# A change to a kernel

A Trainium2 kernel in raw Bass for eight cores. Each change is traced through the code before it is run; then its result is given, and at the end why.

## The inputs

The reference program's inputs, by name, type and shape, before any split over the cores:

~~~text
L0_attn_a_x: float32 [4, 4096, 1024]
L0_attn_a_W1: float32 [1024, 1024]
L0_attn_a_b1: float32 [1024]
L0_attn_a_W2: float32 [1024, 16]
L0_attn_a_b2: float32 [16]
L0_attn_a_W3: float32 [1024, 16]
L0_attn_a_b3: float32 [16]
L0_attn_a_Wl1: float32 [1024, 128]
L0_attn_a_bl1: float32 [128]
L0_attn_a_Wl2: float32 [128, 1024]
L0_attn_a_bl2: float32 [1024]
L0_attn_a_Wf1: float32 [2048, 128]
L0_attn_a_bf1: float32 [128]
L0_attn_a_Wf2: float32 [128, 1024]
L0_attn_a_bf2: float32 [1024]
L0_attn_a_state_init: float32 [1, 1024, 16]
L0_attn_a_A: float32 [1024, 16]
L0_attn_b_in_proj_weight: float32 [3072, 1024]
L0_attn_b_in_proj_bias: float32 [3072]
L0_attn_b_gamma: float32 [1, 1, 3072]
L0_attn_b_linear_alpha: float32 [1, 1, 1024]
L0_attn_b_linear_gamma: float32 [1, 1, 1024]
L0_attn_b_out_proj_weight: float32 [1024, 1024]
L0_attn_b_out_proj_bias: float32 [1024]
L0_ffn_gate_w: float32 [8, 1024]
L0_ffn_w1: float32 [8, 1024, 1024]
L0_ffn_b1: float32 [8, 1024]
L0_ffn_w2: float32 [8, 1024, 1024]
L0_ffn_b2: float32 [8, 1024]
L0_ffn_w3: float32 [8, 1024, 1024]
L0_ffn_b3: float32 [8, 1024]
L0_ffn_sw1: float32 [2048, 1024]
L0_ffn_sw2: float32 [2048, 1024]
L0_ffn_sw3: float32 [1024, 2048]
~~~

## The kernel

This version passes the check below. Parts that the changes do not touch are left out, as marked.

~~~python
import numpy as np
import ml_dtypes
import concourse.bass as bass
import concourse.mybir as mybir
from concourse.bass_utils import run_bass_kernel_spmd
from contextlib import ExitStack
F32 = mybir.dt.float32
BF16 = mybir.dt.bfloat16
U32 = mybir.dt.uint32
AF = mybir.ActivationFunctionType
ALU = mybir.AluOpType
AX = mybir.AxisListType
# ... lines 13 to 20 left out
TILE = 256
SLOTS = 23
# ... lines 23 to 28 left out
O_LN = O_CB + 1024
S0 = O_LN + 896
# ... lines 31 to 38 left out
class Sig:
    def __init__(self, ctx, nc, name, values, step=1):
        self.sem = ctx.enter_context(nc.semaphore(name))
        self.step = step
        self.n = 0
        self.values = values.setdefault(name, {})
    def inc(self, inst, *key):
        inst.then_inc(self.sem, self.step)
        self.n += self.step
        if key:
            self.values[key] = self.n
    def mark(self, *key):
        self.values[key] = self.n
    def of(self, *key):
        return self.values.get(key, 1)
def build_once(values):
    nc = bass.Bass("TRN2", target_bir_lowering=False, dynamic_dma_scratch_size=SCRATCH)
    dr = {}
    def din(name, shape, dtype=F32):
        dr[name] = nc.dram_tensor(name, list(shape), dtype, kind="ExternalInput")
    def dtmp(name, shape, dtype):
        dr[name] = nc.dram_tensor(name, list(shape), dtype, kind="Internal")
    din("x_tok", (TPC, D))
    din("c_f32", (128, C_IN)); din("c_b16", (128, 512), BF16)
    din("c_sel", (16, 2048), BF16)
    din("aWk", (128, 9216)); din("aWf", (128, 4352))
    din("bW", (128, 32768)); din("bG", (4, 1024)); din("bA", (1, 1024)); din("bB", (32, 128)); din("bBg", (32, 128))
    din("fW1", (1024, 8192)); din("fW2", (1024, 8192)); din("fW3", (1024, 8192)); din("fSw", (768, 8192))
    din("fB23", (128, 128))
    dtmp("w1b", (1024, 8192), BF16); dtmp("w2b", (1024, 8192), BF16); dtmp("w3b", (1024, 8192), BF16)
    dtmp("swb", (768, 8192), BF16); dtmp("wab", (128, 32768), BF16)
    din("dgd", (1024, 1280))
    dtmp("cmat", (16, 2048), BF16); dtmp("b23b", (24, 2048), BF16); dtmp("bqb", (3, 4096), BF16)
    dtmp("xsd", (SLOTS * TILE, D), BF16); dtmp("yd", (SLOTS * TILE, D), F32)
    out_tok = nc.dram_tensor("out_tok", [TPC, D], F32, kind="ExternalOutput")
    with ExitStack() as ctx:
        at = nc.alloc_sbuf_tensor_at
        X = at("X", [128, 16384], F32, offset=O_X)
# ... lines 77 to 79 left out
        AK = at("AK", [128, 9216], BF16, offset=S0)
        XTB = at("XTB", [128, 16384], BF16, offset=S0 + 18432)
        H2 = at("H2", [128, 2048], BF16, offset=S0 + 51200)
        SB = at("SB", [128, 2048], F32, offset=S0 + 55296)
        C16 = at("C16", [16, 2048], BF16, offset=S0 + 63488)
        SEL = at("SEL", [16, 2048], BF16, offset=S0 + 67584)
        P = S0 + 71680
        CBT = at("CBT", [128, 10240], BF16, offset=P)
        DEL = [at(f"DEL{i}", [128, 1024], F32, offset=P + 20480 + 4096 * i) for i in range(2)]
        T1 = at("T1", [128, 1024], F32, offset=P + 28672)
# ... lines 90 to 96 stand in the diff
        A_XT = [at(f"A_XT{i}", [128, 4096], BF16, offset=P + 18944 + 8192 * i) for i in range(2)]
        A_HL = at("A_HL", [128, 512], BF16, offset=P + 35328)
        A_LIF = at("A_LIF", [128, 4096], BF16, offset=P + 47104)
        A_BM = at("A_BM", [16, 512], F32, offset=P + 55296)
        A_BC = at("A_BC", [16, 512], F32, offset=P + 67584)
        ONE32 = at("ONE32", [128, 128], F32, offset=P + 57344)
        BI = at("BI", [128, 512], F32, offset=P + 57856)
        BIS = [at(f"BIS{i}", [128, 128], BF16, offset=P + 59904 + 256 * i) for i in range(6)]
        WFB = [at(f"WFB{i}", [128, 1024], F32, offset=P + 36864 + 4096 * i) for i in range(2)]
        WOB = [at(f"WOB{i}", [128, 1024], BF16, offset=P + 45056 + 28672 * i) for i in range(2)]
        WSC = at("WSC", [128, 1024], F32, offset=P + 69632)
        FWR = [at(f"FWR{i}", [128, 8192], BF16, offset=S0 + 16384 * i) for i in range(4)]
        XNT = at("XNT", [128, 16384], BF16, offset=S0 + 65536)
        G = S0 + 98304
# ... lines 111 to 128 left out
        BWQ = at("BWQ", [128, 24576], BF16, offset=S0)
        BWO = at("BWO", [128, 8192], BF16, offset=S0 + 49152)
        B_XT = at("B_XT", [128, 4096], BF16, offset=S0 + 65536)
        QKV = [at(f"QKV{i}", [128, 11264], BF16, offset=S0 + 73728 + 22528 * i) for i in range(2)]
        Q = S0 + 118784
# ... lines 134 to 140 left out
        PS = [ctx.enter_context(nc.psum_tensor(f"psum{i}", [128, 1024], F32)) for i in range(4)]
# ... lines 142 to 145 left out
        te = Sig(ctx, nc, "tensor_results", values)
        ve = Sig(ctx, nc, "vector_results", values)
        ac = Sig(ctx, nc, "scalar_results", values)
        po = Sig(ctx, nc, "pool_results", values)
        ld_c = Sig(ctx, nc, "constants_loaded", values, 16)
        ld_sel = Sig(ctx, nc, "selectors_loaded", values, 16)
        ld_x = [Sig(ctx, nc, f"x{j}_loaded", values, 16) for j in range(4)]
        ld_af = Sig(ctx, nc, "first_weights_a_loaded", values, 16)
        ld_a2 = Sig(ctx, nc, "weights_a_f2_loaded", values, 16)
        ld_a1 = Sig(ctx, nc, "weights_a_1_loaded", values, 16)
        ld_al = Sig(ctx, nc, "alpha_loaded", values, 16)
        ld_g = Sig(ctx, nc, "scales_b_loaded", values, 16)
        ld_bi = Sig(ctx, nc, "bias_rows_loaded", values, 16)
# ... lines 159 to 165 stand in the diff
        pre = [Sig(ctx, nc, f"weights_cast{i}", values, 16) for i in range(3)]
        ld_fw = [Sig(ctx, nc, f"expert_weights{i}_loaded", values, 16) for i in range(4)]
        ld_sw = [Sig(ctx, nc, f"shared_weights{i}_loaded", values, 16) for i in range(4)]
        ld_b23 = Sig(ctx, nc, "expert_biases_loaded", values, 16)
        st_xs = [Sig(ctx, nc, f"rows{i}_dispatched", values, 16) for i in range(8)]
        ld_xs = [Sig(ctx, nc, f"slot_rows{i}_loaded", values, 16) for i in range(2)]
        st_y = [Sig(ctx, nc, f"slot_results{i}_stored", values, 16) for i in range(2)]
        ld_yg = [Sig(ctx, nc, f"results{i}_gathered", values, 16) for i in range(4)]
        ld_bw = Sig(ctx, nc, "weights_b_loaded", values, 16)
        st_o = Sig(ctx, nc, "output_stored", values, 16)
        def stage_end(e, sig, k):
            if sig is not None:
                sig.mark("end", k)
            for s in (te, ve, ac, po):
# ... lines 180 to 193 left out
        def norm_vector(e, L, tiles):
# ... lines 195 to 210 left out
            ve.inc(e.tensor_scalar(y.bitcast(U32), w.bitcast(U32), -1.0, 1597463007.0, ALU.mult, ALU.add))
            for _ in range(3):
                e.wait_ge(ve.sem, ve.n)
                ve.inc(e.tensor_tensor(w, y, y, ALU.mult))
                e.wait_ge(ve.sem, ve.n)
                ve.inc(e.tensor_tensor(w, w, v, ALU.mult))
                e.wait_ge(ve.sem, ve.n)
                ve.inc(e.tensor_scalar(w, w, -0.5, 1.5, ALU.mult, ALU.add))
                e.wait_ge(ve.sem, ve.n)
                ve.inc(e.tensor_tensor(y, y, w, ALU.mult), "rstd", L)
# ... lines 221 to 225 left out
        def fold_sync(e):
            def load(u):
                t = FOLDS[u]
                if u > 1:
                    e.wait_ge(po.sem, po.of("fold", u - 2))
                elif u == 1:
                    e.wait_ge(po.sem, po.of("value_scale"))
                ld_wf[u % 2].inc(e.dma_start(out=WFB[u % 2][:, :], in_=dr["bW"][:, t * 1024:(t + 1) * 1024]), u)
            def scales(r):
                ld_g.inc(e.dma_start(out=WSC[:, :], in_=bass.AP(dr["bG"], r * 1024, [[0, 128], [1, 1024]])), r)
            ld_al.inc(e.dma_start(out=WFB[1][:, :], in_=bass.AP(dr["bA"], 0, [[0, 128], [1, 1024]])), "all")
# ... lines 237 to 239 left out
            for u in range(32):
                e.wait_ge(po.sem, po.of("fold", u))
                st_wf[u % 2].inc(e.dma_start(out=dr["wab"][:, FOLDS[u] * 1024:(FOLDS[u] + 1) * 1024], in_=WOB[u % 2][:, :]), u)
# ... lines 243 to 246 left out
        def fold_gpsimd(e, u):
            if u == 0:
                e.wait_ge(ld_g.sem, ld_g.of(2))
                e.wait_ge(ld_al.sem, ld_al.of("all"))
                po.inc(e.tensor_tensor(WSC[:, :], WSC[:, :], WFB[1][:, :], ALU.mult), "value_scale")
                e.wait_ge(po.sem, po.of("value_scale"))
            elif u % 8 == 0:
                e.wait_ge(ld_g.sem, ld_g.of((0, 1, 3)[u // 8 - 1]))
                if u == 8:
                    po.inc(e.tensor_scalar_mul(WSC[:, :], WSC[:, :], 0.125), "query_scale")
                    e.wait_ge(po.sem, po.of("query_scale"))
            e.wait_ge(ld_wf[u % 2].sem, ld_wf[u % 2].of(u))
            if u > 1:
                e.wait_ge(st_wf[u % 2].sem, st_wf[u % 2].of(u - 2))
            po.inc(e.tensor_tensor(WOB[u % 2][:, :], WFB[u % 2][:, :], WSC[:, :], ALU.mult), "fold", u)
        def a1_sync(e):
            for j in range(4):
                src = bass.AP(dr["x_tok"], j * 128 * 1024, [[1024, 128], [512 * 1024, 4], [1, 1024]])
                ld_x[j].inc(e.dma_start(out=X[:, j * 4096:(j + 1) * 4096].rearrange("p (a b) -> p a b", b=1024),
                                        in_=src), "x")
                if j == 0:
                    ld_c.inc(e.dma_start(out=CBF[:, :], in_=dr["c_b16"][:, :]))
                    ld_c.inc(e.dma_start(out=CF[:, 0:C_IN], in_=dr["c_f32"][:, :]), "all")
            ld_sel.inc(e.dma_start(out=SEL[:, :], in_=dr["c_sel"][:, :]), "all")
            ld_bi.inc(e.dma_start(out=BI[0:32, 0:128], in_=dr["bB"][:, :]))
            ld_bi.inc(e.dma_start(out=BI[0:32, 128:256], in_=dr["bBg"][:, :]))
            ld_bi.inc(e.dma_start(out=BI[:, 256:384], in_=dr["fB23"][:, :]), "all")
            fold_sync(e)
            e.wait_ge(ve.sem, ve.of("bias_rows", 3))
            for h in range(3):
                st_bi.inc(e.dma_start(out=bass.AP(dr["bqb"], h * 4096, [[128, 32], [1, 128]]), in_=BIS[h][0:32, :]))
            for h in range(3):
                st_bi.inc(e.dma_start(out=bass.AP(dr["b23b"], h * 8 * 2048, [[128, 128], [1, 128]]),
                                      in_=BIS[3 + h][:, :]), "all" if h == 2 else h)
        def broadcast_c(e, h, i):
            src = bass.AP(dr["cmat"], POOL_N[i] * 2048 + h * 1024, [[0, 128], [1, 1024]])
            ld_cb[i].inc(e.dma_start(out=CBT[:, i * 1024:(i + 1) * 1024], in_=src), h)
        def cast_block(e, b):
            if b < 3 or b >= 27:
                r = b if b < 3 else b - 24
                src, dst = dr["fSw"][r * 128:(r + 1) * 128, :], dr["swb"][r * 128:(r + 1) * 128, :]
            else:
                ex, m = (b - 3) // 3, (b - 3) % 3
                rows = slice(ex * 128, (ex + 1) * 128)
                src, dst = dr[("fW1", "fW3", "fW2")[m]][rows, :], dr[("w1b", "w3b", "w2b")[m]][rows, :]
            pre[0 if b < 3 else 1 if b < 27 else 2].inc(e.dma_start(out=dst.rearrange("p (a b) -> p a b", b=1024),
                                in_=src.rearrange("p (a b) -> p a b", b=1024)), b)
        def a1_gpsimd(e):
            ld_af.inc(e.dma_start(out=AFW[:, :].rearrange("p (a b) -> p a b", b=1088),
                                  in_=dr["aWf"][:, :].rearrange("p (a b) -> p a b", b=1088)), "all")
            ld_a2.inc(e.dma_start(out=AK[:, 0:1024], in_=dr["aWk"][:, 0:1024]), "all")
# ... lines 298 to 310 stand in the diff
                e.wait_ge(st_wf[b].sem, st_wf[b].of(30 + b))
        def a1_tensor(e):
            def transposes(j):
                for s in range(4):
                    i = 4 * j + s
                    e.wait_ge(ve.sem, ve.of("a_xn", i))
                    if i > 1:
                        e.wait_ge(ac.sem, ac.of("a_xt", i - 2))
                    for dc in range(NCK):
                        m = e.transpose(bank16(i % 2)[:, dc * 128:(dc + 1) * 128],
# ... lines 321 to 355 left out
                                start=True, stop=True), "wf2", j, mc)
            def narrow(j, name):
                if name == "w3":
                    e.wait_ge(ac.sem, ac.of("bm", j))
                elif j > 0:
                    e.wait_ge(ac.sem, ac.of("sb", j - 1))
                for k in range(NCK):
                    e.wait_ge(ve.sem, ve.of("xtb", j, k))
                    m = e.matmul(bank(7)[0:16, :], af(name, k * 16, 16), XTB[:, k * 2048 + j * 512:k * 2048 + (j + 1) * 512],
                                 start=(k == 0), stop=(k == 7))
# ... lines 366 to 372 stand in the diff
            e.wait_ge(ld_af.sem, ld_af.of("all"))
            wl1(0)
            for mc in range(NCK):
                wl2(0, mc)
            transposes(1)
            wf1(0)
            e.wait_ge(ld_a2.sem, ld_a2.of("all"))
            for j in range(4):
                wf2(j, 0)
                wf2(j, 1)
                if j < 3:
                    wl1(j + 1)
                if j > 0:
                    bcsum(j - 1)
# ... lines 387 to 397 left out
            bcsum(3)
        def a1_scalar(e):
# ... lines 400 to 410 left out
            def lift(j):
                if j > 0:
                    e.wait_ge(te.sem, te.of("wf1", j - 1))
                for mc in range(NCK):
                    e.wait_ge(te.sem, te.of("wl2", j, mc))
                    ac.inc(e.activation(A_LIF[:, mc * 512:(mc + 1) * 512], bank(3 + mc % 2), AF.Tanh,
                                        bias=cf(C_BL2 + mc)), "lif", j, mc)
            def hidden(j):
                e.wait_ge(te.sem, te.of("wf1", j))
                ac.inc(e.activation(H2[:, j * 512:(j + 1) * 512], bank(2), AF.Relu, bias=cf(C_BF1)), "hf", j)
# ... lines 421 to 427 stand in the diff
                ac.inc(e.activation(C16[:, j * 512:(j + 1) * 512], bank(7)[0:16, :], AF.Identity,
                                    bias=CF[0:16, C_B23 + 1:C_B23 + 2]), "cm", j)
                if j % 2 == 1:
                    h = j // 2
                    e.wait_ge(ac.sem, ac.of("cm", j))
                    st_c[h].inc(e.dma_start(out=dr["cmat"][:, h * 1024:(h + 1) * 1024],
                                            in_=C16[:, h * 1024:(h + 1) * 1024]), h)
            def sums(j):
                e.wait_ge(te.sem, te.of("bcsum", j))
                ac.inc(e.copy(SB[:, j * 512:(j + 1) * 512], bank(7)), "sb", j)
            e.wait_ge(ld_c.sem, ld_c.of("all"))
# ... lines 439 to 443 left out
            for j in range(4):
                if j < 3:
                    hidden_low(j + 1)
                if j > 0:
                    sums(j - 1)
                if j < 3:
                    lift(j + 1)
                rows_b(j)
                if j < 3:
                    hidden(j + 1)
                if j < 2:
                    evict(j + 2)
# ... lines 456 to 462 stand in the diff
                norm_vector(e, ("a", j), range(4 * j, 4 * j + 4))
                e.wait_ge(ve.sem, ve.of("rstd", ("a", j)))
                for i in range(4 * j, 4 * j + 4):
                    if i >= 8:
                        e.wait_ge(te.sem, te.of("a_tr", i - 8))
                    ve.inc(e.tensor_scalar(A_XN[i % 8][:, :], xt_(i), mean(i), rstd(i), ALU.subtract, ALU.mult),
                           "a_xn", i)
            def bias_rows():
                e.wait_ge(ld_bi.sem, ld_bi.of("all"))
                ve.inc(e.tensor_tensor(BI[0:32, 0:128], BI[0:32, 0:128], BI[0:32, 128:256], ALU.mult))
# ... lines 473 to 490 left out
            e.wait_ge(ld_c.sem, ld_c.of("all"))
            ve.inc(e.tensor_scalar_min(cf(C_AM, 128), cf(C_A, 128), 0.0))
            ve.inc(e.tensor_scalar(cf(C_NAP, 128), cf(C_A, 128), 0.0, -1.0, ALU.max, ALU.mult))
            norm(1)
            norm(2)
            for j in range(4):
                for mc in range(NCK):
                    e.wait_ge(te.sem, te.of("wf2", j, mc))
                    ve.inc(e.tensor_scalar_add(XTB[:, mc * 2048 + j * 512:mc * 2048 + (j + 1) * 512],
# ... lines 500 to 505 stand in the diff
        def a2_tensor(e):
            def z(k):
                h, dc = k // NCK, k % NCK
                if k > 1:
                    e.wait_ge(ve.sem, ve.of("mid", 16 * (k - 1) - 1))
                for j in range(2):
                    for kc in range(NCK):
                        o = kc * 2048 + h * 1024 + j * 512
                        m = e.matmul(zp(k)[:, j * 512:(j + 1) * 512], ak("w1", kc * 1024 + dc * 128, 128),
# ... lines 515 to 530 left out
            def spread(k, i):
                q = 16 * k + DVE_N[i]
                h, n = q // 128, q % 16
                for j in range(2):
                    m = e.matmul(PS[2][:, j * 512:(j + 1) * 512], SEL[:, n * 128:(n + 1) * 128],
                                 C16[:, h * 1024 + j * 512:h * 1024 + (j + 1) * 512], start=True, stop=True)
# ... lines 537 to 542 left out
            e.wait_ge(ld_sel.sem, ld_sel.of("all"))
            e.wait_ge(ld_a1.sem, ld_a1.of("all"))
# ... lines 545 to 547 left out
            for k in range(16):
                if k > 0:
                    e.wait_ge(ve.sem, ve.of("oc", k - 1))
                for n in range(N16):
                    q = 16 * k + n
                    if n in POOL_N:
# ... lines 554 to 556 left out
                        e.wait_ge(po.sem, po.of("p", q))
# ... lines 558 to 577 left out
        def a2_scalar(e):
            def delta(k):
                e.wait_ge(ve.sem, ve.of("rz", k))
                ac.inc(e.activation(OT[:, :], OT[:, :], AF.Exp, bias=cf(C_AB1 + k % NCK)))
                e.wait_ge(ac.sem, ac.n)
                ac.inc(e.activation(OT[:, :], OT[:, :], AF.Ln, bias=1.0), "ln1p", k)
            def exp1(q):
                k, n = q // 16, q % 16
                if n == 0:
                    e.wait_ge(po.sem, po.of("del", k))
                if q >= RING_A:
# ... lines 589 to 599 stand in the diff
            for q in range(256):
                if q + 2 < 256:
                    exp1(q + 2)
                e.wait_ge(ve.sem, ve.of("mid", q))
# ... lines 604 to 611 stand in the diff
                e.wait_ge(te.sem, te.of("z", k))
                if k > 1:
                    e.wait_ge(ac.sem, ac.of("e1", 16 * (k - 1) - 1))
                    e.wait_ge(ve.sem, ve.of("delp", k - 2))
                    e.wait_ge(te.sem, te.of("turn", k - 2))
                ve.inc(e.tensor_scalar(DEL[k % 2][:, :], zp(k)[:, :], cf(C_AB1 + dc), 0.0, ALU.add, ALU.max), "r", k)
                e.wait_ge(ve.sem, ve.of("r", k))
                ve.inc(e.scalar_tensor_tensor(OT[:, :], DEL[k % 2][:, :], -2.0, zp(k)[:, :], ALU.mult, ALU.add), "rz", k)
            def delta_copy(k):
                e.wait_ge(po.sem, po.of("del", k))
                e.wait_ge(ve.sem, ve.of("rz", k))
                ve.inc(e.tensor_copy(zp(k)[:, :], DEL[k % 2][:, :]), "delp", k)
            def first_term(k):
                dc = k % NCK
                e.wait_ge(po.sem, po.of("del", k))
# ... lines 627 to 629 left out
                ve.inc(e.scalar_tensor_tensor(T1[:, :], PS[2][:, :], cf(C_BF2 + dc), DEL[k % 2][:, :],
                                              ALU.add, ALU.mult), "t1", k)
            def mid(q):
# ... lines 633 to 638 left out
                ve.inc(e.scalar_tensor_tensor(r[:, :], zp(k)[:, :], cf(c), r[:, :], ALU.mult, ALU.subtract),
                       "mid", q)
            def copy_out(k):
# ... lines 642 to 644 left out
                if k < 15:
                    e.wait_ge(po.sem, po.of("del", k + 1))
                e.wait_ge(po.sem, po.of("t1", k))
# ... lines 648 to 658 left out
            for q in range(256):
# ... lines 660 to 662 left out
                if n in DVE_N:
# ... lines 664 to 666 left out
                    ve.inc(e.scalar_tensor_tensor(r[:, :], r[:, :], cf(C_ST + (k % NCK) * 16 + n), PS[2][:, :],
                                                  ALU.mult, ALU.mult), "p", q)
# ... lines 669 to 679 left out
        def a2_gpsimd(e):
            def delta(k):
                e.wait_ge(ve.sem, ve.of("rz", k))
                e.wait_ge(ac.sem, ac.of("ln1p", k))
                po.inc(e.tensor_tensor(DEL[k % 2][:, :], DEL[k % 2][:, :], OT[:, :], ALU.add), "del", k)
            def first_term(k):
                h = k // NCK
                e.wait_ge(ve.sem, ve.of("t1", k))
                po.inc(e.tensor_tensor(T1[:, :], T1[:, :], SB[:, h * 1024:(h + 1) * 1024], ALU.mult), "t1", k)
# ... lines 689 to 691 left out
            for q in range(256):
                k, n = q // 16, q % 16
                r = RING[q % RING_A]
                if n in POOL_N:
# ... lines 696 to 699 left out
                    po.inc(e.tensor_tensor(r[:, :], r[:, :], CBT[:, i * 1024:(i + 1) * 1024], ALU.mult), "p", q)
# ... lines 701 to 707 left out
            for i in range(2):
                pre[i].mark("all")
        def a2_sync(e):
            def load_diagonals(k):
                if k > 1:
                    e.wait_ge(te.sem, te.of("acc", 16 * (k - 1) - 1))
                dc = k % NCK
                ld_dg[k % 2].inc(e.dma_start(out=DIAG[k % 2][:, :], in_=dr["dgd"][dc * 128:(dc + 1) * 128, :]), k)
            load_diagonals(0)
            e.wait_ge(st_c[0].sem, st_c[0].of(0))
            for i in range(10):
                broadcast_c(e, 0, i)
            for k in range(1, 16):
                load_diagonals(k)
                if k == 8:
                    e.wait_ge(st_c[1].sem, st_c[1].of(1))
                    for i in range(10):
                        e.wait_ge(po.sem, po.of("p", 16 * 7 + POOL_N[i]))
                        broadcast_c(e, 1, i)
        LG, PR, KY, O1, O2, PA, SM, B1S = 0, 128, 256, 384, 512, 640, 768, 912
        S_POS, S_REC, S_W1, S_K, S_W2, S_NT, S_END, S_BASE, S_E = (SM + c for c in (0, 32, 48, 64, 80, 96, 104, 112, 120))
        def rt(c, n):
            return RT[:, c:c + n]
        def by_tile(c):
            return RT[:, c:c + 128].rearrange("p (t e) -> p t e", e=8)
        def over_experts(c):
            return RT[:, c:c + 16].unsqueeze(2).to_broadcast([128, 16, 8])
# ... lines 735 to 741 left out
        def gate_tensor(e, f):
# ... lines 743 to 761 left out
            for i in range(NTI - 1):
                e.matmul(bank(7)[:, (i + 1) * 8:128].rearrange("p (t e) -> p t e", e=8), ONEB,
                         ohb[:, i * 8:(i + 1) * 8].unsqueeze(1).to_broadcast([128, NTI - 1 - i, 8]),
# ... lines 765 to 769 left out
            for i in range(NTI):
                e.wait_ge(te.sem, te.of("f_tr", f, i))
                if i > 1:
                    e.wait_ge(te.sem, te.of("logit", f, i - 2))
                ac.inc(e.copy(F_XT[i % 2][:, :], PS[i % 2][:, :]), "f_xt", f, i)
                ac.inc(e.copy(XNT[:, :].rearrange("p (k t) -> p k t", t=2048)[:, :, i * 128:(i + 1) * 128],
                              PS[i % 2][:, :].rearrange("p (k t) -> p k t", t=128)), "xnt", f, i)
            e.wait_ge(ve.sem, ve.of("lg", f))
            ac.inc(e.activation(rt(PR, 128), rt(LG, 128), AF.Exp), "gexp", f)
        def gate_vector(e, f):
# ... lines 780 to 787 stand in the diff
                for i in range(4 * j, 4 * j + 4):
                    if i > 1:
                        e.wait_ge(te.sem, te.of("f_tr", f, i - 2))
                    ve.inc(e.tensor_scalar(F_XN[i % 2][:, :], xt_(i), mean(i), rstd(i), ALU.subtract, ALU.mult),
                           "f_xn", f, i)
            e.wait_ge(te.sem, te.of("logit", f, NTI - 1))
            do(e.tensor_copy(rt(LG, 128), bank(6)[:, 0:128]))
            do(e.tensor_reduce(rt(S_POS, 16), by_tile(LG), AX.X, ALU.max))
            do(e.tensor_tensor(by_tile(LG), by_tile(LG), over_experts(S_POS), ALU.subtract), "lg", f)
            e.wait_ge(ac.sem, ac.of("gexp", f))
            do(e.tensor_reduce(rt(S_POS, 16), by_tile(PR), AX.X, ALU.add))
            do(e.reciprocal(rt(S_REC, 16), rt(S_POS, 16)))
            do(e.tensor_tensor(by_tile(PR), by_tile(PR), over_experts(S_REC), ALU.mult))
            src = PR
            for w, oh in ((S_W1, O1), (S_W2, O2)):
                do(e.tensor_reduce(rt(w, 16), by_tile(src), AX.X, ALU.max))
                do(e.tensor_tensor(by_tile(KY), by_tile(src), over_experts(w), ALU.is_ge))
                do(e.tensor_tensor(rt(KY, 128), rt(KY, 128), cf(C_KEY, 128), ALU.mult))
                do(e.tensor_reduce(rt(S_K, 16), by_tile(KY), AX.X, ALU.max))
                do(e.tensor_tensor(by_tile(oh), by_tile(KY), over_experts(S_K), ALU.is_equal))
                if oh == O1:
                    do(e.scalar_tensor_tensor(rt(LG, 128), rt(O1, 128), -2.0, rt(PR, 128), ALU.mult, ALU.add))
# ... lines 810 to 812 left out
            for c, w in ((0, S_W1), (1, S_W2)):
                do(e.tensor_tensor(LNB[:, 144 + 16 * c:160 + 16 * c], rt(w, 16), LNB[:, 32:48], ALU.mult))
                do(e.scalar_tensor_tensor(LNB[:, 176 + 16 * c:192 + 16 * c], means, -1.0,
                                          LNB[:, 144 + 16 * c:160 + 16 * c], ALU.mult, ALU.mult), "row_scale", f, c)
            grid = RT[:, KY:KY + 64].rearrange("p (a b) -> p a b", b=8)
            e.wait_ge(te.sem, te.of("rank", f))
            do(e.tensor_tensor(grid, bank(7)[:, 128:136].unsqueeze(2).to_broadcast([128, 8, 8]),
                               cf(C_THR, 64).rearrange("p (a b) -> p a b", b=8), ALU.is_gt))
            do(e.tensor_reduce(rt(S_NT, 8), grid, AX.X, ALU.add))
            do(e.tensor_tensor(grid, cf(C_LT8, 64).rearrange("p (a b) -> p a b", b=8),
                               rt(S_NT, 8).unsqueeze(1).to_broadcast([128, 8, 8]), ALU.mult))
            do(e.tensor_reduce(rt(S_END, 8), grid, AX.X, ALU.add))
            do(e.tensor_tensor(rt(S_BASE, 8), rt(S_END, 8), rt(S_NT, 8), ALU.subtract))
            do(e.tensor_scalar_mul(rt(S_BASE, 8), rt(S_BASE, 8), float(TILE)))
            tiles = RT[:, LG:LG + SLOTS * 8].rearrange("p (t e) -> p t e", e=8)
            do(e.tensor_tensor(tiles, rt(S_END, 8).unsqueeze(1).to_broadcast([128, SLOTS, 8]),
                               cf(C_TIDX, SLOTS * 8).rearrange("p (t e) -> p t e", e=8), ALU.is_le))
            do(e.tensor_reduce(rt(S_E, SLOTS), tiles, AX.X, ALU.add))
            do(e.tensor_scalar_min(rt(S_E, SLOTS), rt(S_E, SLOTS), 7.0))
            do(e.tensor_scalar(RTI[:, 0:SLOTS], rt(S_E, SLOTS), 128.0, cf(C_PIDX), ALU.mult, ALU.add), "expert", f)
            do(e.tensor_tensor(by_tile(PA), bank(7)[:, 0:128].rearrange("p (t e) -> p t e", e=8),
                               rt(S_BASE, 8).unsqueeze(1).to_broadcast([128, 16, 8]), ALU.add))
            for c, oh in ((0, O1), (1, O2)):
                do(e.tensor_tensor(rt(KY, 128), rt(oh, 128), rt(PA, 128), ALU.mult))
                do(e.tensor_reduce(rt(S_POS + 16 * c, 16), by_tile(KY), AX.X, ALU.add))
            do(e.tensor_copy(RTI[:, 24:56], rt(S_POS, 32)), "slot", f)
            do(e.tensor_scalar(OHT[:, 0:SLOTS], RT[0:24, S_E:S_E + SLOTS], CF[0:24, C_PMOD:C_PMOD + 1], None,
                               ALU.is_equal), "oht", f)
            do(e.tensor_tensor(RT[:, O1:O1 + SLOTS * 8].rearrange("p (t e) -> p t e", e=8),
                               rt(S_E, SLOTS).unsqueeze(2).to_broadcast([128, SLOTS, 8]),
                               cf(C_EIDX, 8).unsqueeze(1).to_broadcast([128, SLOTS, 8]), ALU.is_equal), "ohe", f)
        def gate_gpsimd(e, f):
            onehot = RT[:, O1:O1 + SLOTS * 8].rearrange("p (t e) -> p t e", e=8)
            acc = RT[:, B1S:B1S + SLOTS * 8].rearrange("p (t c) -> p t c", c=8)
            tmp = RT[:, 568:568 + SLOTS * 8].rearrange("p (t c) -> p t c", c=8)
            e.wait_ge(ve.sem, ve.of("ohe", f))
            for ex in range(E8):
                if ex > 0:
                    e.wait_ge(po.sem, po.n)
                po.inc(e.tensor_tensor(acc if ex == 0 else tmp,
                                       onehot[:, :, ex:ex + 1].to_broadcast([128, SLOTS, 8]),
                                       cf(C_B1 + ex * 8, 8).unsqueeze(1).to_broadcast([128, SLOTS, 8]), ALU.mult))
                if ex > 0:
                    e.wait_ge(po.sem, po.n)
                    po.inc(e.tensor_tensor(acc, acc, tmp, ALU.add), "b1s", f)
        def shared_sync(e, f, h):
            e.wait_ge(pre[2 * h].sem, pre[2 * h].of("all"))
            for m in range(3):
# ... lines 861 to 863 left out
                ld_sw[wbuf(f, g)].inc(e.dma_start(out=FWR[wbuf(f, g)][:, :], in_=dr["swb"][r:r + 128, :]), f, g)
        def shared_tensor(e, f, h):
# ... lines 866 to 900 left out
            else:
                e.wait_ge(ve.sem, ve.of("xst", f, SLOTS - 1))
                e.wait_ge(ac.sem, ac.of("x3", f, SLOTS - 1, 3))
# ... lines 904 to 909 left out
        def shared_scalar(e, f, h):
# ... lines 911 to 913 left out
            else:
                for s in range(2):
                    e.wait_ge(st_y[s].sem, st_y[s].of(f, SLOTS - 1))
# ... lines 917 to 930 left out
        def shared_vector(e, f, h):
            def add(tc):
                for d in range(8):
# ... lines 934 to 937 left out
                    else:
                        e.wait_ge(po.sem, po.of("comb", f, i))
# ... lines 940 to 942 left out
            for tc in range(4):
                for ic in range(8):
                    u = tc * 8 + ic
                    if h == 0 and ic % 2 == 0:
# ... lines 947 to 950 left out
                        ve.inc(e.tensor_scalar(XSB[q % 8][:, :], xt_(i), LNB[:, 144 + i:145 + i], LNB[:, 176 + i:177 + i],
                                               ALU.mult, ALU.add), "xs", f, q)
# ... lines 953 to 956 left out
                    ve.inc(e.tensor_tensor(PRB[h][tc % 2][:, ic * 512:(ic + 1) * 512], SIL[:, (u % 2) * 512:(u % 2 + 1) * 512],
                                           bank(2 + ic % 2), ALU.mult), "prod", f, h, u)
# ... lines 959 to 961 left out
        def gather_weights(e, f, g):
            t, m = (g - 3) // 3, (g - 3) % 3
            free_weights(e, f, g)
            b = wbuf(f, g)
            ld_fw[b].inc(e.indirect_dma_start(
                out=FWR[b][:, :], out_offset=None, in_=dr[("w1b", "w3b", "w2b")[m]][:, :],
                in_offset=bass.IndirectOffsetOnAxis(ap=RTI[:, t:t + 1], axis=0)), f, g)
        def routed_gpsimd(e, f):
            if f == 0:
                for b in range(27, 30):
                    cast_block(e, b)
                pre[2].mark("all")
# ... lines 974 to 981 stand in the diff
                    e.wait_ge(ve.sem, ve.of("xs", f, q))
                else:
                    e.wait_ge(ac.sem, ac.of("xs", f, q))
                st_xs[q % 8].inc(e.indirect_dma_start(
                    out=dr["xsd"][:, :], out_offset=bass.IndirectOffsetOnAxis(ap=slot_row(q), axis=0),
                    in_=XSB[q % 8][:, :], in_offset=None), f, q)
                if q == 3:
                    gate_gpsimd(e, f)
            for g in range(4, 72):
                gather_weights(e, f, g)
        def routed_sync(e, f):
            for b in range(8):
                e.wait_ge(st_xs[b].sem, st_xs[b].of(f, 2 * NTI - 8 + b))
            for t in range(SLOTS + 2):
                if t < SLOTS:
                    if t > 1:
                        e.wait_ge(te.sem, te.of("xs_tr", f, t - 2))
                    ld_xs[t % 2].inc(e.dma_start(
                        out=XSL[t % 2][:, :].rearrange("p (s d) -> p s d", d=1024),
                        in_=dr["xsd"][t * TILE:(t + 1) * TILE, :].rearrange("(s p) d -> p s d", p=128)), f, t)
                if t > 1:
                    for s in range(2):
                        e.wait_ge(ve.sem, ve.of("y", f, t - 2, 2 * s + 1))
                        r = (t - 2) * TILE + s * 128
                        st_y[s].inc(e.dma_start(out=dr["yd"][r:r + 128, :], in_=YS[s][:, :]), f, t - 2)
        def routed_tensor(e, f):
# ... lines 1008 to 1023 left out
            for t in range(SLOTS):
                xst, hb = XST[t % 2], HB[t % 2]
                oh = OHT[:, t:t + 1].to_broadcast([24, 128])
                w = weights(t, 0)
                e.wait_ge(ve.sem, ve.of("xst", f, t))
                for hc in range(NCK):
# ... lines 1030 to 1033 left out
                    for kc in range(NCK):
                        m = e.matmul(bank(2 + hc % 2)[:, 0:TILE], w[:, kc * 1024 + hc * 128:kc * 1024 + (hc + 1) * 128],
                                     xst[:, kc * TILE:(kc + 1) * TILE], start=(kc == 0), stop=(kc == NCK - 1))
# ... lines 1037 to 1039 left out
                for v in range(4):
# ... lines 1041 to 1045 left out
                    for kc in range(NCK):
                        e.matmul(bank(4 + nh), xst[:, kc * TILE + s * 128:kc * TILE + (s + 1) * 128],
# ... lines 1048 to 1051 left out
                if t < SLOTS - 1:
# ... lines 1053 to 1055 left out
                for v in range(4):
# ... lines 1057 to 1061 left out
                    for kc in range(NCK):
                        e.matmul(bank(6 + nh), hb[:, kc * TILE + s * 128:kc * TILE + (s + 1) * 128],
# ... lines 1064 to 1067 left out
        def routed_scalar(e, f):
            e.wait_ge(po.sem, po.of("b1s", f))
# ... lines 1070 to 1072 left out
            for t in range(SLOTS):
                if t > 1:
                    e.wait_ge(te.sem, te.of("x2", f, t - 2, 3))
                for hc in range(NCK):
                    e.wait_ge(te.sem, te.of("h", f, t, hc))
                    ac.inc(e.activation(HB[t % 2][:, hc * TILE:(hc + 1) * TILE], bank(2 + hc % 2)[:, 0:TILE], AF.Silu,
# ... lines 1079 to 1084 left out
        def routed_vector(e, f):
            def turned(t):
# ... lines 1087 to 1089 left out
                for s in range(2):
                    ve.inc(e.tensor_copy(
                        XST[t % 2][:, :].rearrange("p (k t) -> p k t", t=TILE)[:, :, s * 128:(s + 1) * 128],
                        bank16(s).rearrange("p (k t) -> p k t", t=128)), "xst", f, t)
            turned(0)
            for t in range(SLOTS):
                if t < SLOTS - 1:
                    turned(t + 1)
                for v in range(4):
# ... lines 1099 to 1104 left out
                    ve.inc(e.tensor_tensor(YS[s][:, o:o + 512], bank(6 + v % 2), X3S[s][:, o:o + 512], ALU.mult),
                           "y", f, t, v)
        def combine_gpsimd(e, f):
            def gather(q):
                if q >= 4:
                    e.wait_ge(po.sem, po.of("comb_q", f, q - 4))
                ld_yg[q % 4].inc(e.indirect_dma_start(
                    out=YG[q % 4][:, :], out_offset=None, in_=dr["yd"][:, :],
                    in_offset=bass.IndirectOffsetOnAxis(ap=slot_row(q), axis=0)), f, q)
            for s in range(2):
                e.wait_ge(st_y[s].sem, st_y[s].of(f, SLOTS - 1))
            e.wait_ge(te.sem, te.of("x2", f, SLOTS - 1, 3))
# ... lines 1117 to 1119 left out
            for q in range(2 * NTI):
# ... lines 1121 to 1123 left out
                if q % 2 == 1:
                    e.wait_ge(po.sem, po.of("comb_q", f, q - 1))
                po.inc(e.tensor_tensor(xt_(q // 2), xt_(q // 2), YG[q % 4][:, :], ALU.add), "comb_q", f, q)
                if q % 2 == 1:
                    po.mark("comb", f, q // 2)
        def ffn_sync(e, f):
            shared_sync(e, f, 0)
            ld_b23.inc(e.dma_start(out=B23[:, :], in_=dr["b23b"][:, :]), f)
# ... lines 1132 to 1163 left out
        def b_sync(e):
            for t in range(24):
                part, kc = t // 8, t % 8
                o = kc * 3072 + part * 1024
                ld_bw.inc(e.dma_start(out=BWQ[:, o:o + 1024], in_=dr["wab"][:, t * 1024:(t + 1) * 1024]))
            ld_bw.inc(e.dma_start(out=BWO[:, :], in_=dr["wab"][:, 24576:32768]))
            ld_bw.inc(e.dma_start(out=BRW[:, :], in_=dr["bqb"][:, :]), "all")
        def b_tensor(e):
            ones = CBF[0:3, 256:384]
            def project(bb):
# ... lines 1174 to 1181 left out
                if bb == 0:
                    e.wait_ge(ld_bw.sem, ld_bw.of("all"))
# ... lines 1184 to 1261 left out
        def b_vector(e):
# ... lines 1263 to 1265 left out
            def norm(bb):
# ... lines 1267 to 1269 left out
                for i in t:
                    if i > 0:
                        e.wait_ge(te.sem, te.of("b_tr", i - 1))
                    ve.inc(e.tensor_scalar(B_XN[:, :], xt_(i), mean(i), rstd(i), ALU.subtract, ALU.mult), "b_xn", i)
# ... lines 1274 to 1279 left out
            def scores(bb):
                for s, sp in ((1, 2), (1, 3), (2, 3)):
                    ve.inc(e.memset(score(s, sp), -1e30))
                for s in range(1, 4):
                    for sp in range(s + 1):
                        e.wait_ge(ac.sem, ac.of("qkv", column(4 * bb + s, 3)))
                        ve.inc(e.tensor_tensor(PROD[:, :], qkv(bb, s, 0), qkv(bb, sp, 1), ALU.mult))
# ... lines 1287 to 1289 left out
                do(e.tensor_tensor(pairs, pairs, top.unsqueeze(2).to_broadcast([128, 3, 4, 16]), ALU.subtract), "shift", bb)
# ... lines 1291 to 1293 left out
                do(e.tensor_tensor(pairs, pairs, den.unsqueeze(2).to_broadcast([128, 3, 4, 16]), ALU.mult), "prob", bb)
            def values_of(bb):
                e.wait_ge(ac.sem, ac.of("qkv", column(4 * bb + 3, 5)))
                for s in (1, 2, 3):
                    i = 4 * bb + s
                    for sp in range(s + 1):
                        p = score(s, sp).unsqueeze(2).to_broadcast([128, 16, 64])
                        do(e.tensor_tensor(heads(OACC[:, :] if sp == 0 else PROD[:, :]), heads(qkv(bb, sp, 2)), p, ALU.mult))
# ... lines 1302 to 1365 left out
        def gpsimd_program(e):
            a1_gpsimd(e)
            stage_end(e, po, 0)
            a1_stored(e)
            a2_gpsimd(e)
            stage_end(e, po, 1)
            ffn_gpsimd(e, 0)
            stage_end(e, po, 2)
            stage_end(e, po, 3)
            ffn_gpsimd(e, 1)
        block = ctx.enter_context(nc.Block())
# ... lines 1377 to 1382 left out
def build_program():
    values = {}
    build_once(values)
    return build_once(values)
def chunks(w):
    k, n = w.shape
    return np.ascontiguousarray(w.reshape(k // 128, 128, n).transpose(1, 0, 2).reshape(128, k // 128 * n))
def _prep_inputs(inputs):
    f = lambda name: np.asarray(inputs["L0_" + name], dtype=np.float32)
    g = {}
    g["aWk"] = np.concatenate([f("attn_a_Wf2"), chunks(f("attn_a_W1"))], axis=1)
    g["aWf"] = np.concatenate([chunks(f("attn_a_Wl1")), f("attn_a_Wl2"), chunks(f("attn_a_Wf1")),
                               chunks(f("attn_a_W2")), chunks(f("attn_a_W3"))], axis=1)
    wi = f("attn_b_in_proj_weight").T.reshape(8, 128, 3, 1024).transpose(1, 2, 0, 3).reshape(128, 24576)
    g["bW"] = np.concatenate([wi, chunks(f("attn_b_out_proj_weight").T)], axis=1)
    lin_gamma = f("attn_b_linear_gamma").reshape(1, 1024)
    gamma = f("attn_b_gamma").reshape(3, 1024)
    g["bG"] = np.concatenate([gamma, lin_gamma], axis=0)
    g["bA"] = f("attn_b_linear_alpha").reshape(1, 1024)
    g["bB"] = np.concatenate([f("attn_b_in_proj_bias").reshape(24, 128), f("attn_b_out_proj_bias").reshape(8, 128)])
    for name, key in (("fW1", "ffn_w1"), ("fW2", "ffn_w2"), ("fW3", "ffn_w3")):
        g[name] = np.concatenate([chunks(f(key)[e].T) for e in range(E8)], axis=0)
# ... lines 1405 to 1409 left out
    g["fSw"] = np.concatenate(sw, axis=0)
    g["fB23"] = np.concatenate([f("ffn_b2"), f("ffn_b3")], axis=1).reshape(128, 128)
    p = np.arange(128)
    c = np.zeros((128, C_IN), np.float32)
    c[:, C_ID:C_ID + 128] = np.eye(128)
    c[:, C_KEY:C_KEY + 128] = np.tile(8.0 - np.arange(8), 16)[None]
    c[:, C_TIDX:C_TIDX + 184] = np.repeat(np.arange(SLOTS), 8)[None]
    c[:, C_THR:C_THR + 64] = np.tile(np.arange(8) * float(TILE), 8)[None]
    c[:, C_LT8:C_LT8 + 64] = (np.arange(8)[None, :] <= np.arange(8)[:, None]).reshape(1, 64)
    c[:, C_EIDX:C_EIDX + 8] = np.arange(8)[None]
    c[:, C_PIDX] = p
    c[:, C_PMOD] = p % 8
    c[:, C_GW:C_GW + 64] = chunks(np.ascontiguousarray(f("ffn_gate_w").T))
# ... lines 1423 to 1429 left out
    c[:, C_ST:C_ST + 128] = chunks(f("attn_a_state_init")[0])
    c[0:16, C_B23] = f("attn_a_b2")
    c[0:16, C_B23 + 1] = f("attn_a_b3")
    g["c_f32"] = c
    b = np.zeros((128, 512), np.float32)
    b[:, 0:128] = np.eye(128)
    b[:, 128:256] = (p[:, None] < p[None, :])
    b[:, 256:384] = 1.0
    g["c_b16"] = b.astype(ml_dtypes.bfloat16)
    g["c_sel"] = np.repeat(np.eye(16, dtype=np.float32), 128, axis=1).astype(ml_dtypes.bfloat16)
    dg = np.zeros((8, 128, len(POOL_N), 128), np.float32)
    dg[:, p, :, p] = f("attn_a_state_init")[0].reshape(8, 128, 16)[:, :, list(POOL_N)].transpose(1, 0, 2)
    g["dgd"] = dg.reshape(1024, 128 * len(POOL_N))
    g["bBg"] = np.concatenate([gamma.reshape(24, 128), lin_gamma.reshape(8, 128)])
    return {k: np.ascontiguousarray(v) for k, v in g.items()}
def kernel(**inputs):
    x = np.asarray(inputs["L0_attn_a_x"])
    B, L, _ = x.shape
    shared = _prep_inputs(inputs)
    nc = build_program()
    in_maps = []
    for c in range(8):
        m = dict(shared)
        m["x_tok"] = np.ascontiguousarray(x[:, c * 512:(c + 1) * 512, :], dtype=np.float32).reshape(B * 512, D)
        in_maps.append(m)
    res = run_bass_kernel_spmd(nc, in_maps, core_ids=list(range(8)))
    out = np.empty((B, L, D), np.float32)
# ... lines 1457 to 1459 left out
~~~

## The check

Each version is built for the chip and then run in the instruction-level simulator with its race detector on. The run must end, and the outputs must be finite and agree with the reference within bounds. A version can fail by a data race, a semaphore race, a deadlock, NaN or inf, wrong values, a read of memory that it has not written, or a refusal by the build. The simulator fills memory that was never written with NaN and refuses most reads of bytes that still belong to an earlier tile. The race detector takes semaphore waits and drains, with what follows from them, as order. Queue order serves between TensorE's matmuls and transposes, except in the row-tile case below; on another engine it does not order a compute instruction's write after an earlier compute instruction's read, whatever the distance. It also counts as data races, when nothing orders them, two engines on one PSUM bank and 32-partition quadrant, reads included; two matmuls from different row tiles of one tiling mode into one bank and quadrant; and two Pool instructions in which different Q7 cores both read or both write the same 16 partitions, the cores being counted from each operand's start partition. A wait on an engine's compute instruction covers its earlier compute instructions. Most reads of SBUF or PSUM bytes last written under another tensor's name are refused, padding included.

## Change 1, to the kernel above

~~~diff
--- before.py
+++ after.py
@@ -90,7 +90,6 @@
         OT = at("OT", [128, 1024], F32, offset=P + 32768)
         DIAG = [at(f"DIAG{i}", [128, 1280], F32, offset=P + 36864 + 5120 * i) for i in range(2)]
         RING = [at(f"RING{i}", [128, 1024], F32, offset=P + 47104 + 4096 * i) for i in range(RING_A)]
-        ZB = at("ZB", [128, 256], BF16, offset=S0 + 147488)
         AFW = at("AFW", [128, 4352], BF16, offset=P)
         A_XN = [at(f"A_XN{i}", [128, 1024], BF16, offset=P + (8704 if i < 5 else 61440 - 10240) + 2048 * i)
                 for i in range(8)]
@@ -159,7 +158,6 @@
         ld_wf = [Sig(ctx, nc, f"weight_b{i}_loaded", values, 16) for i in range(2)]
         st_wf = [Sig(ctx, nc, f"weight_b{i}_stored", values, 16) for i in range(2)]
         st_bi = Sig(ctx, nc, "bias_rows_stored", values, 16)
-        st_z = Sig(ctx, nc, "slots_cleared", values, 16)
         st_c = [Sig(ctx, nc, f"c{h}_stored", values, 16) for h in range(2)]
         ld_cb = [Sig(ctx, nc, f"c_broadcast{i}", values, 16) for i in range(10)]
         ld_dg = [Sig(ctx, nc, f"diagonals{i}_loaded", values, 16) for i in range(2)]
@@ -298,13 +296,8 @@
             e.wait_ge(ld_x[3].sem, ld_x[3].of("x"))
             ld_a1.inc(e.dma_start(out=AK[:, 1024:9216].rearrange("p (a b) -> p a b", b=1024),
                                   in_=dr["aWk"][:, 1024:9216].rearrange("p (a b) -> p a b", b=1024)), "all")
-            for j in range(4):
-                for u in range(8 * j, 8 * j + 8):
-                    fold_gpsimd(e, u)
-                e.wait_ge(ac.sem, ac.of("cm", j))
-                if j > 0:
-                    e.wait_ge(te.sem, te.of("bcsum", j - 1))
-                po.inc(e.tensor_tensor(A_BC[:, :], A_BM[:, :], C16[:, j * 512:(j + 1) * 512], ALU.mult), "bc", j)
+            for u in range(32):
+                fold_gpsimd(e, u)
         def a1_stored(e):
             e.wait_ge(st_bi.sem, st_bi.of("all"))
             for b in range(2):
@@ -366,7 +359,7 @@
                 te.inc(m, name, j)
             def bcsum(j):
                 e.wait_ge(ac.sem, ac.of("cm", j))
-                e.wait_ge(po.sem, po.of("bc", j))
+                e.wait_ge(ve.sem, ve.of("bc", j))
                 te.inc(e.matmul(bank(7), ONE32[0:16, :], A_BC[:, :], start=True, stop=True), "bcsum", j)
             e.wait_ge(ld_c.sem, ld_c.of("all"))
             transposes(0)
@@ -421,7 +414,7 @@
             def rows_b(j):
                 e.wait_ge(te.sem, te.of("w2", j))
                 if j > 0:
-                    e.wait_ge(po.sem, po.of("bc", j - 1))
+                    e.wait_ge(ve.sem, ve.of("bc", j - 1))
                 ac.inc(e.activation(A_BM[:, :], bank(7)[0:16, :], AF.Identity, bias=CF[0:16, C_B23:C_B23 + 1]), "bm", j)
             def rows_c(j):
                 e.wait_ge(te.sem, te.of("w3", j))
@@ -456,7 +449,6 @@
                 rows_c(j)
             sums(3)
         def a1_vector(e):
-            ve.inc(e.memset(ZB[:, :], 0.0), "zero")
             ve.inc(e.memset(ONE32[:, :], 1.0), "ones")
             def norm(j):
                 e.wait_ge(ld_x[j].sem, ld_x[j].of("x"))
@@ -500,6 +492,11 @@
                                                bank(5 + mc % 2), cf(C_BF2 + mc)), "xtb", j, mc)
                 if j == 0:
                     norm(3)
+                e.wait_ge(ac.sem, ac.of("cm", j))
+                if j > 0:
+                    e.wait_ge(te.sem, te.of("bcsum", j - 1))
+                ve.inc(e.tensor_tensor(A_BC[:, :], A_BM[:, :], C16[:, j * 512:(j + 1) * 512], ALU.mult), "bc", j)
+                if j == 0:
                     bias_rows()
         def zp(k):
             return PS[1] if k % 2 == 0 else PS[3]
@@ -589,11 +586,6 @@
                     e.wait_ge(te.sem, te.of("acc", q - RING_A))
                 c = C_AM + (k % NCK) * 16 + n
                 ac.inc(e.activation(RING[q % RING_A][:, :], DEL[k % 2][:, :], AF.Exp, scale=cf(c)), "e1", q)
-            def clear_slots():
-                n = SLOTS * TILE * 8 // 256
-                e.wait_ge(ve.sem, ve.of("zero"))
-                st_z.inc(e.dma_start(out=bass.AP(dr["xsd"], 0, [[n * 256, 128], [256, n], [1, 256]]),
-                                     in_=ZB[:, :].unsqueeze(1).to_broadcast([128, n, 256])), "all")
             delta(0)
             for q in range(2):
                 exp1(q)
@@ -604,8 +596,6 @@
                 ac.inc(e.activation(RING[q % RING_A][:, :], RING[q % RING_A][:, :], AF.Exp, bias=1.0), "g", q)
                 if q % 16 == 8 and q < 240:
                     delta(q // 16 + 1)
-                if q == 144:
-                    clear_slots()
         def a2_vector(e):
             def relu(k):
                 dc = k % NCK
@@ -780,8 +770,6 @@
             def do(inst, *key):
                 ve.inc(inst, *key)
                 e.wait_ge(ve.sem, ve.n)
-            if f == 0:
-                e.wait_ge(st_z.sem, st_z.of("all"))
             for j in range(4):
                 norm_vector(e, ("f", f, j), range(4 * j, 4 * j + 4))
                 e.wait_ge(ve.sem, ve.of("rstd", ("f", f, j)))
@@ -974,8 +962,6 @@
             e.wait_ge(pre[1].sem, pre[1].of("all"))
             e.wait_ge(ve.sem, ve.of("expert", f))
             gather_weights(e, f, 3)
-            if f == 0:
-                e.wait_ge(st_z.sem, st_z.of("all"))
             e.wait_ge(ve.sem, ve.of("slot", f))
             for q in range(2 * NTI):
                 if q % 2 == 0:
~~~

### Trace

1. Hunks in order.
 - ZB (128x256 BF16 at S0+147488) goes.
 - Semaphore `st_z` goes.
 - `a1_gpsimd` loses the four `bc` products and their waits; 32 plain folds remain.
 - `bcsum` waits for `bc` on `ve`.
 - `rows_b` does the same.
 - `a1_vector` drops the ZB memset.
 - `a1_vector` gains the `bc` product on A_BM, C16 and A_BC, between norm(3) and bias_rows at j=0.
 - `clear_slots`, a DMA from ZB over DRAM `xsd`, goes, and so does its call at q == 144.
 - Both `st_z` waits, in `gate_vector` and `routed_gpsimd`, go.

2. Are the operands of the new Vector product legal? `e.tensor_tensor(A_BM[:, :], C16[:, j * 512:(j + 1) * 512], ALU.mult)` into A_BC takes 16x512 F32 and 16x512 BF16 and writes 16x512 F32, all in SBUF. A_BM and C16 are 16-partition tensors used from row 0, so both inputs start in quadrant 0. The different-quadrant hazard that the Trainium skill describes for VectorE does not arise.

3. Who writes those bytes before the read? A_BM comes from `rows_b(j)` on the scalar engine, C16 from `rows_c(j)`. The wait for `cm` j names a later scalar instruction than `bm` j, and a wait on an engine's compute instruction covers its earlier compute instructions. Both are ordered.

4. Is A_BC overwritten early? At j=1 the product waits for `bcsum` 0, the matmul that reads A_BC; at j=3 it waits for `bcsum` 2. A_BM is rewritten by `rows_b(j)` only after `bc` j-1, now on `ve.sem`. A_BC occupies P+67584 to P+69632 and WSC starts at P+69632, so the folds that now run freely do not touch it. These reuses are ordered.

5. Can the new Vector wait close a cycle? At j=0, Vector finishes xtb(0,0..7), runs norm(3), then waits for `cm` 0. That needs w3(0) on TensorE, which needs xtb(0,k), already issued, and `bm` 0.
 The scalar queue, before rows_c(0), takes hidden_low(1), lift(1), rows_b(0), hidden(1) and evict(2). evict(2) needs transposes(2), hence a_xn 8..11, from norm(2) ahead of the loop. norm(3), for i=12..15, waits for a_tr 4..7, from transposes(1) ahead of TensorE's loop. Neither lies behind `bc` 0.

6. Middle trip, j=1. TensorE issues wf2(1,0), wf2(1,1), wl1(2), bcsum(0). bcsum(0) needs `bc` 0, which needs `cm` 0, from TensorE's previous trip as the printed order suggests. Vector's xtb(1,*) follow `bc` 0. transposes(3) needs a_xn 12..15, which norm(3) issues before the wait. Vector's `bc` 1 needs `cm` 1 and bcsum 0, neither of which needs xtb(2,*).
 Last trip: `bc` 3 needs `cm` 3 and bcsum 2; the final bcsum(3) follows it. Lines 387 to 397 are left out, so the place of `narrow` inside the trip is not shown; no printed line makes a cycle.

7. bias_rows now stands behind `bc` 0. The sync queue waits for `bias_rows` 3 only after `fold_sync`, and the folds wait for Pool, loads and stores alone. The Pool no longer waits for `cm` or `bcsum`, so this only loosens it. No stall follows.

8. Which waits went with ZB? The memset's key "zero" was awaited only in `clear_slots`, which is gone. The `gate_vector` wait held back writes over ZB's place while the clearing DMA read it; with ZB gone it guards nothing. No dangling name remains in the printed lines.

9. What did `clear_slots` supply? Its access pattern has n = 23 * 256 * 8 / 256 = 184 blocks of 256, 47104 elements on each of 128 rows, in all 6029312 = 5888 * 1024. That is the whole of `xsd`, shape (SLOTS * TILE, D). The question is whether anything else writes every row before it is read.

10. The only other printed writer is the scatter in `routed_gpsimd`, `out=dr["xsd"][:, :]` through `slot_row(q)`. For q = 0..31 it moves 128 rows each: 32 * 128 = 4096 rows. `xsd` has 5888, so at least 1792 rows are written by nothing in pass f=0, whatever the routing. `dtmp` makes `xsd` "Internal", so no input fills it.

11. Are those rows read? `routed_sync` runs t in range(25) and for every t < 23 loads `in_=dr["xsd"][t * TILE:(t + 1) * TILE, :]` into XSL[t % 2]. t=0 reads rows 0..255, t=11 rows 2816..3071, t=22 rows 5632..5887. No register or condition skips an empty tile. Each expert's range is rounded up to 256 rows, so part-filled tiles have unwritten tails, and tiles past S_END are wholly unwritten. The waits on `st_xs` order the scatters but cannot write the missing rows.

12. Could the gap be harmless? Unwritten rows hold NaN in the simulator. They enter XSL, are turned into XST by the transposes, and feed the expert matmuls. The token index stays separate through `h` and `x2`, and combine gathers only `slot_row(q)` rows of `yd`, so the NaN might stay out of the output if the transposes keep rows apart. That does not rescue the run: a read of unwritten memory is itself a failure, and NaN would stand on the way in XSL, PSUM and YS.

13. Weighing. The moved product is ordered by its waits in the printed lines. The removed clearing leaves at least 1792 rows of `xsd` never written, yet all 5888 are loaded in pass 0, on every schedule and every routing. The unwritten read is met at the load, before any NaN result. The forecast is a failure by reading never-written memory, with NaN on the way as the nearest alternative report.

Verdict before the run: it reads memory that it has not written, or goes out of bounds (chance of passing: 6 in 100).

### Result

The version produced NaN or inf.

~~~text
NonfiniteError: xsd has 231424 nan elements, 88.28125%
~~~

## Trying a fix

Steps 9 to 11 found it. 231424 at 88.28125% is out of 262144 elements, one TILE load of `xsd`: 226 of 256 rows never scattered. Deleting `clear_slots` did it, so the clearing returns with ZB, `st_z` and both waits.

~~~diff
--- before.py
+++ after.py
@@ -91,4 +91,5 @@
         DIAG = [at(f"DIAG{i}", [128, 1280], F32, offset=P + 36864 + 5120 * i) for i in range(2)]
         RING = [at(f"RING{i}", [128, 1024], F32, offset=P + 47104 + 4096 * i) for i in range(RING_A)]
+        ZB = at("ZB", [128, 256], BF16, offset=S0 + 147488)
         AFW = at("AFW", [128, 4352], BF16, offset=P)
         A_XN = [at(f"A_XN{i}", [128, 1024], BF16, offset=P + (8704 if i < 5 else 61440 - 10240) + 2048 * i)
@@ -159,4 +160,5 @@
         st_wf = [Sig(ctx, nc, f"weight_b{i}_stored", values, 16) for i in range(2)]
         st_bi = Sig(ctx, nc, "bias_rows_stored", values, 16)
+        st_z = Sig(ctx, nc, "slots_cleared", values, 16)
         st_c = [Sig(ctx, nc, f"c{h}_stored", values, 16) for h in range(2)]
         ld_cb = [Sig(ctx, nc, f"c_broadcast{i}", values, 16) for i in range(10)]
@@ -450,4 +452,5 @@
             sums(3)
         def a1_vector(e):
+            ve.inc(e.memset(ZB[:, :], 0.0), "zero")
             ve.inc(e.memset(ONE32[:, :], 1.0), "ones")
             def norm(j):
@@ -587,4 +590,9 @@
                 c = C_AM + (k % NCK) * 16 + n
                 ac.inc(e.activation(RING[q % RING_A][:, :], DEL[k % 2][:, :], AF.Exp, scale=cf(c)), "e1", q)
+            def clear_slots():
+                n = SLOTS * TILE * 8 // 256
+                e.wait_ge(ve.sem, ve.of("zero"))
+                st_z.inc(e.dma_start(out=bass.AP(dr["xsd"], 0, [[n * 256, 128], [256, n], [1, 256]]),
+                                     in_=ZB[:, :].unsqueeze(1).to_broadcast([128, n, 256])), "all")
             delta(0)
             for q in range(2):
@@ -597,4 +605,6 @@
                 if q % 16 == 8 and q < 240:
                     delta(q // 16 + 1)
+                if q == 144:
+                    clear_slots()
         def a2_vector(e):
             def relu(k):
@@ -771,4 +781,6 @@
                 ve.inc(inst, *key)
                 e.wait_ge(ve.sem, ve.n)
+            if f == 0:
+                e.wait_ge(st_z.sem, st_z.of("all"))
             for j in range(4):
                 norm_vector(e, ("f", f, j), range(4 * j, 4 * j + 4))
@@ -963,4 +975,6 @@
             e.wait_ge(ve.sem, ve.of("expert", f))
             gather_weights(e, f, 3)
+            if f == 0:
+                e.wait_ge(st_z.sem, st_z.of("all"))
             e.wait_ge(ve.sem, ve.of("slot", f))
             for q in range(2 * NTI):
~~~

The DMA again writes all 5888 rows of `xsd` before the first scatter, and the `gate_vector` wait keeps ZB's 512 bytes until it has been read. ZB starts at P+75808, above WOB[1], which ends at P+75776. The `bc` products stay on Vector; the run already passed that stage without a stall. What remains is a race in left-out lines that the NaN hid. That risk is small. Chance of passing: 92 in 100.

The patched version passed the check.

The pass confirms that zeroing all of `xsd` before the scatter cures the fault; no chip ran the patched version. It restores every clearing line and so gives up that half of the change, while the `bc` products stay on Vector. That `gate_vector` has to guard ZB's bytes is a guess at left-out buffers, and no run tested that wait alone. The code printed shows no second place to mend.

## Why change 1 failed

The check's rule decides the case: memory that was never written holds NaN. In the passing kernel the clearing DMA protected these loads, with the `st_z` wait of `routed_gpsimd` ahead of the scatter, so that zeros could not land on scattered rows.

A chip would read whatever HBM held. No run shows whether a NaN row would spoil its neighbours in the TensorE transpose.

The trace in hindsight. Steps 9 to 11 decided it, and their counts hold.

Step 13 is right that the fault is "met at the load". Its forecast, which the verdict repeats, named the wrong report: it took never-written memory as the message and NaN as only "the nearest alternative report". The check reported that very load as a `NonfiniteError` on `xsd`; no separate error came first.

Step 6 left the place of `narrow` open. The patched version keeps the moved `bc` product and passes, so its order stands in the simulator. Step 8's account of writes over "ZB's place" rests on left-out buffers; the patched version has the `gate_vector` wait again, so its run does not test that. For a chip the pass settles nothing.

To carry over. When a change removes a clearing write from a buffer that is filled by a scatter, compare the rows scattered with the rows loaded. Under this check, padding rows that are loaded unconditionally need a writer ordered before the load, even if their results are never gathered.
